# A change to a kernel

A Trainium2 kernel in raw Bass. Each change is traced through the code before it is run; then its result is given, and at the end why.

## The inputs

The reference program's inputs, by name, type and shape:

~~~text
x: float32 [3125, 96]
src: int32 [100000]
dst: int32 [100000]
edge_attr_16: float32 [100000, 16]
L0_gnn_bias1: float32 [96]
L0_gnn_bias2: float32 [96]
L0_gnn_gamma: float32 [96]
L0_gnn_beta: float32 [96]
L1_gnn_W_self1: float32 [96, 96]
L1_gnn_W_neigh1: float32 [96, 96]
L1_gnn_b1: float32 [96]
L1_gnn_W_self2: float32 [96, 96]
L1_gnn_W_neigh2: float32 [96, 96]
L1_gnn_b2: float32 [96]
L2_gnn_W1: float32 [96, 96]
L2_gnn_att_src1: float32 [96]
L2_gnn_att_dst1: float32 [96]
L2_gnn_b1: float32 [96]
L2_gnn_W2: float32 [96, 96]
L2_gnn_att_src2: float32 [96]
L2_gnn_att_dst2: float32 [96]
L2_gnn_b2: float32 [96]
L2_gnn_gn_weight: float32 [96]
L2_gnn_gn_bias: float32 [96]
L2_gnn_gn_mean_scale: float32 [96]
~~~

## The kernel

This version passes the check below. Parts that the changes do not touch are left out, as marked.

~~~python
from collections import namedtuple
from contextlib import ExitStack, contextmanager
import concourse.bass as bass
from concourse import mybir
F32, F16 = mybir.dt.float32, mybir.dt.float16
I32 = mybir.dt.int32
ALU = mybir.AluOpType
ACT = mybir.ActivationFunctionType
AX = mybir.AxisListType.X
P = 128
N = 3125
E = 100000
C = 96
NT = -(-N // P)
# ... lines 15 to 73 left out
def semaphores(nc, k, phase, names):
    held = namedtuple(phase, names)(*[nc.alloc_semaphore(f"{phase}_{n}") for n in names.split()])
    k.held.extend(held)
    return held
# ... lines 78 to 100 left out
def build_adjacency(nc, k, d, c):
    def sb(name, shape, dt):
        return c.enter_context(nc.sbuf_tensor(name, shape, dt))
# ... lines 104 to 198 left out
        chain = Chain(pool, pool_chain)
# ... lines 200 to 216 left out
    def _(dve):
        chain = Chain(dve, dve_chain)
# ... lines 219 to 237 left out
        for s in range(SLICES):
            dve.tensor_tensor(below[s].rearrange("p (s a b) -> p s a b", s=n, b=2),
                              bound[0:EP, :].rearrange("p (a b) -> p a b", b=2).unsqueeze(1).to_broadcast([EP, n, NW // 2, 2]),
                              sample[0:EP, s * n:(s + 1) * n, :].unsqueeze(2).to_broadcast([EP, n, NW // 2, 2]),
                              ALU.is_gt).then_inc(below_ready, 1)
# ... lines 243 to 290 left out
        chain(nc.vector.scalar_tensor_tensor(out=part_sum[:, :], in0=part_sum[:, :], scalar=C / 4, in1=part_sum[:, :],
                                             op0=ALU.mult, op1=ALU.mult))
# ... lines 293 to 413 left out
    def _(act):
# ... lines 415 to 418 left out
        nc.scalar.activation(dst_scaled, dst, ACT.Copy, scale=HALF * NT).then_inc(scaled_ready, 1)
# ... lines 420 to 431 left out
        def distances(load, q):
# ... lines 433 to 435 left out
            for w in range(QUAD):
                at = (q - quads(load)[0]) * QUAD + w
                nc.scalar.activation(distance[:, q % 2, w, :], codes_iota[:, FROM[-1]:CODES], ACT.Abs,
                                     bias=negative[:, load % 2, at:at + 1]).then_inc(distance_ready, 1)
        def one_hot(q):
# ... lines 441 to 443 left out
            nc.scalar.activation(hot_codes(q % 2, WT - 1), distance[:, q % 2, :, :], ACT.Relu, scale=-1 / HALF,
                                 bias=1.0).then_inc(act_hot_ready, 1)
# ... lines 446 to 449 left out
        for p in range(PAIRS):
# ... lines 451 to 455 left out
            nc.scalar.activation(k.ADJ[:, :, 2 * p * W:2 * (p + 1) * W].rearrange("p t (b o) -> p t b o", o=W),
                                 counts_of(2 * (p % HELD), 2), ACT.Copy, scale=UNIT).then_inc(stored, 1)
# ... lines 458 to 460 left out
        with act.If(again):
            act.sem_inc(g_stored, 1)
            with act.Fori(0, NW) as w:
                act.wait_ge(g_window_done, w + 1)
                nc.scalar.activation(k.ADJ[:, :, bass.ds(w * W, W)].unsqueeze(2),
                                     counts_of(0, 1), ACT.Copy, scale=UNIT).then_inc(g_stored, 1)
# ... lines 467 to 471 left out
CHUNK = 4
# ... lines 473 to 486 left out
def pe_aggregate(k, nc, pe, s, y, y_ready, reads, cols, after, drained=None, between=None):
# ... lines 488 to 510 left out
def act_high(nc, k, g, high, y):
    nc.scalar.activation(part(y, 0, g), tiles(k.H, g), ACT.Copy, scale=SCALE).then_inc(high, 1)
# ... lines 513 to 536 left out
def act_normalise_rows(nc, k, act, s, g):
    act.wait_ge(s.row_shift, g + 1)
    for t in range(g * G, (g + 1) * G):
        nc.scalar.activation(k.H[:, t, :], k.X[:, t, :], ACT.Relu, scale=k.row_scale[:, t:t + 1],
                             bias=k.row_shift[:, t:t + 1]).then_inc(s.normal, 1)
# ... lines 542 to 554 left out
def turn_tiles(nc, k, pe, tiles_turned, first, end):
    for t in range(first, end):
        a, z = turned_at(t)
        last = nc.tensor.transpose(flat(k.ps[0:C, :, :])[:, a:z], k.H[:, t, :], k.ident[:, :])
        if t % CHUNK == CHUNK - 1 or t == NT - 1:
            last.then_inc(tiles_turned, 1)
def measure(nc, k, dve, tiles_turned, measured, n):
    nodes = min(CHUNK * P, N - n * CHUNK * P)
    at = turned_at(n * CHUNK)[0]
    dve.wait_ge(tiles_turned, n + 1)
    dve.bn_stats(k.column_stats[:, n, :], flat(k.ps[0:C, :, :])[:, at:at + nodes]).then_inc(measured, 1)
# ... lines 566 to 568 left out
def convolutions(nc, k, d, c, block):
    s = semaphores(nc, k, "c1", "chain vectors columns centred clipped root value high "
                   "y_ready summed emptied in_clipped in_root factor h_ready tiles_turned measured var_h dev_h affine gated back")
    u = semaphores(nc, k, "c2", "value high y_ready summed emptied added biased next_high next_y " + ROW_NAMES)
    w = semaphores(nc, k, "weights", "loads turned copied")
    bias, bias2 = (k.work[:, n * C:(n + 1) * C] for n in range(2))
    gamma, beta, mean, var, less, dev, scale, shift = (k.columns[:, n:n + 1] for n in range(8))
# ... lines 576 to 586 left out
    def _(sp):
        load_rows(sp, [(bias, d.bias1), (bias2, d.bias2)], s.vectors)
# ... lines 589 to 594 left out
        sp.wait_ge(s.vectors, 2 * 16)
# ... lines 596 to 598 left out
    def _(dve):
        chain = Chain(dve, s.chain)
# ... lines 601 to 615 left out
        chain(nc.vector.scalar_tensor_tensor(out=k.dis[:, :], in0=k.out_deg[:, :], scalar=1.0, in1=k.out_norm,
                                             op0=ALU.min, op1=ALU.mult))
# ... lines 618 to 621 left out
        def finish(n, first, end):
# ... lines 623 to 626 left out
            for j in range(first, end):
                nc.vector.scalar_tensor_tensor(out=k.H[:, j, :], in0=k.H[:, j, :], scalar=k.in_norm[:, j:j + 1], in1=bias,
                                               op0=ALU.mult, op1=ALU.add).then_inc(s.h_ready, 1)
        spans = list(zip(range(len(FINISHED)), (0, *FINISHED), FINISHED))
        dve.wait_ge(s.vectors, 2 * 16)
        for j in range(NT):
# ... lines 633 to 642 left out
            for n, at in enumerate(BN_MEASURE_AT):
                if j == at:
                    measure(nc, k, dve, s.tiles_turned, s.measured, n)
        finish(*spans[-1])
        for n in range(len(BN_MEASURE_AT), NC + 1):
            measure(nc, k, dve, s.tiles_turned, s.measured, n)
        dve.wait_ge(s.columns, 2 * 16)
        dve.wait_ge(s.measured, NC + 1)
# ... lines 651 to 658 left out
        chain(dve.reciprocal(scale, dev))
        chain(dve.tensor_tensor(scale, scale, gamma, ALU.mult))
        nc.vector.scalar_tensor_tensor(out=shift, in0=less, scalar=scale, in1=beta, op0=ALU.mult, op1=ALU.add).then_inc(s.affine, 1)
# ... lines 662 to 691 left out
    def _(act):
# ... lines 693 to 704 left out
        def gate(g):
            if g >= 3:
                act.wait_ge(s.back, g - 2)
            for first, a, z in turned_spans(g * G, (g + 1) * G):
                last = nc.scalar.activation(gates[:, g % 3, (first - g * G) * P:(first - g * G) * P + z - a],
                                            flat(k.ps[0:C, :, :])[:, a:z], ACT.Sigmoid, scale=scale, bias=shift)
# ... lines 711 to 725 left out
    def _(pe):
        def turn(j):
            for at, first, end in BN_TURN_AT:
                if j == at:
# ... lines 730 to 732 left out
                    turn_tiles(nc, k, pe, s.tiles_turned, first, end)
        pe_aggregate(k, nc, pe, s, k.Y, s.y_ready, 2, ONE + 1, turn)
        pe.wait_ge(s.h_ready, NT - 1)
        turn_tiles(nc, k, pe, s.tiles_turned, (NC - 1) * CHUNK, NT - 1)
# ... lines 737 to 742 left out
        turn_tiles(nc, k, pe, s.tiles_turned, NT - 1, NT)
# ... lines 744 to 753 left out
def sage(nc, k, d, c, block):
    names = "high summed emptied agg_ready turned copied product added "
    s = semaphores(nc, k, "sg1", names + "chain inputs parts_ready total_ready bound bound_root weights relu biased")
    u = semaphores(nc, k, "sg2", names + "y_ready stored x_stored adj_stored " + ROW_NAMES)
# ... lines 758 to 788 left out
        chain = Chain(dve, s.chain)
# ... lines 790 to 847 left out
    def _(act):
# ... lines 849 to 855 left out
        def relu(g):
            act.wait_ge(s.added, G * (g + 1))
            nc.scalar.activation(tiles(k.H, g), tiles(k.H, g), ACT.Relu).then_inc(s.relu, 1)
# ... lines 859 to 874 left out
    def _(pe):
# ... lines 876 to 888 left out
        def step(v, w):
            def after(j):
                if j == 0 and v is s:
                    pe.wait_ge(s.parts_ready, 1)
                    nc.tensor.matmul(k.ps[:, PRODUCT, 0:1], k.ones[0:C, :], parts[:, 0:1], start=True,
                                     stop=True).then_inc(s.total_ready, 1)
                if 1 <= j <= NT:
                    turn(j - 1, v)
                if j == 2 and v is s:
                    pe.wait_ge(s.weights, 2)
                if j >= 2:
                    multiply(j - 2, v, w)
            return after
        first, second = step(s, w1), step(u, w2)
# ... lines 903 to 910 left out
def prepare_attention(nc, k, d, c, block, name, layer):
    first = layer == 0
    s = semaphores(nc, k, name, "chain turned copied leaked product emptied_d emptied_a exp_ready t_ready high_ready low_ready "
                   "sized ad_turned ad_copied ad_stored row_0 row_1 extremes ex_turned ex_diag ex_rows")
    weights = k.att_weights[layer]
    ext = k.ext
# ... lines 917 to 923 left out
    k.row_ready = s.row_0, s.row_1
# ... lines 925 to 929 left out
        return flat(k.ps[0:C, g % 2 * 2:g % 2 * 2 + 2, :])[:, 0:G * P]
    def products(g):
        return k.ps[:, 4 + g % 2, 0:G * (C + 2)].rearrange("p (t f) -> p t f", f=C + 2)
    @block.sync
    def _(sp):
        sp.wait_ge(s.ad_copied, 1)
        sp.dma_start(d.a_dst, HT[0][0:NT, 0:P]).then_inc(s.ad_stored, 16)
        sp.wait_ge(s.ad_stored, 16)
        for ch in range(2):
            load_destinations(k, d, sp, ch, k.row_ready[ch])
        if first:
            sp.wait_ge(k.residual_stored, NG * 16)
    @block.vector
    def _(dve):
        chain = Chain(dve, s.chain)
        def evict(g):
            dve.wait_ge(s.product, g + 1)
            dve.tensor_copy(group(k.a_d, g), products(g)[:, :, C + 1])
            dve.tensor_copy(group(k.a_s, g), products(g)[:, :, C]).then_inc(s.emptied_d, 1)
        def scaled(g):
            dve.wait_ge(s.emptied_a, g + 1)
            dve.wait_ge(s.exp_ready, 2 * (g + 1))
            if g == 0 and first:
                dve.wait_ge(k.residual_stored, NG * 16)
            if g == 0 and first:
                dve.wait_ge(s.turned, 2)
            for a in range(2):
                if g:
                    dve.wait_ge(s.low_ready, 2 * (g - 1) + a + 1)
                dve.tensor_tensor(scratch[a], tiles(k.Hg, g)[:, :, 0:BC], group(factors[a], g).unsqueeze(2).to_broadcast([P, G, BC]),
                                  ALU.mult).then_inc(s.t_ready, 1)
        def low(g):
            for a in range(2):
                dve.wait_ge(s.high_ready, 2 * g + a + 1)
                into = tiles(features[a], g)
                nc.vector.scalar_tensor_tensor(out=into[:, :, BC:2 * BC], in0=scratch[a], scalar=FEATURE_SCALE, in1=into[:, :, 0:BC],
                                               op0=ALU.mult, op1=ALU.subtract).then_inc(s.low_ready, 1)
        chain(dve.memset(k.Hg[:, :, C:C + 1], 1.0))
        if first:
            dve.wait_ge(k.adj_stored, NG * 16)
            adj = flat(k.ADJ[:, :, :])
            most = adj[:, 0:(NT - 1) * (NP + P)].rearrange("p (t q) -> p t q", q=NP + P)[:, :, 0:P]
            chain.later(dve.tensor_tensor(most, most, k.loops_h[:, :].unsqueeze(1).to_broadcast([P, NT - 1, P]), ALU.add))
            end = adj[:, (NT - 1) * (NP + P):NT * NP]
            chain.later(dve.tensor_tensor(end, end, k.loops_h[:, :], ALU.add))
        def leaky(g):
            dve.wait_ge(s.copied, g + 1)
            h = HT[g % len(HT)]
            nc.vector.scalar_tensor_tensor(out=h, in0=h, scalar=0.01, in1=h, op0=ALU.mult, op1=ALU.max).then_inc(s.leaked, 1)
        if not first:
            for g in range(len(HT)):
                leaky(g)
        for g in range(NG):
            evict(g)
            if g >= 2:
                low(g - 2)
            if g >= 1:
                scaled(g - 1)
                largest(dve, g - 1)
            if g == 0 and not first:
                leaky(NG - 1)
        dve.wait_ge(s.emptied_d, NG)
        chain.later(dve.tensor_scalar(k.s3[:, :], k.a_s[:, :], -1.0, None, ALU.mult))
        chain(dve.tensor_scalar(k.s2[:, :], k.a_d[:, :], -1.0, None, ALU.mult))
        chain.later(dve.tensor_tensor(k.s2[:, :], k.s2[:, :], k.a_d[:, :], ALU.max))
        chain.later(dve.tensor_reduce(ext[:, 0:1], k.a_s[:, :], axis=AX, op=ALU.max))
        chain.later(dve.tensor_reduce(ext[:, 1:2], k.s3[:, :], axis=AX, op=ALU.max))
        largest(dve, NG - 1)
        dve.wait_ge(s.sized, NG)
        chain.later(dve.tensor_reduce(ext[:, 3:4], size[:, :], axis=AX, op=ALU.max))
        chain(dve.tensor_reduce(ext[:, 2:3], k.s2[:, :], axis=AX, op=ALU.max))
        dve.tensor_scalar(ext[:, 3:4], ext[:, 3:4], SMALL / LARGEST, None, ALU.mult).then_inc(s.extremes, 1)
        low(NG - 2)
        scaled(NG - 1)
        chain.later(dve.tensor_scalar(k.a_s5[:, :], k.a_s[:, :], STEEP, None, ALU.mult))
        dve.wait_ge(s.ex_turned, 1)
        chain(dve.tensor_reduce(ext[0:4, 4:5], k.ps[0:4, 6, 0:P], axis=AX, op=ALU.max))
        dve.tensor_scalar(ext[0:4, 5:9], k.ident[0:4, 0:4], ext[0:4, 4:5], None, ALU.mult).then_inc(s.ex_diag, 1)
        low(NG - 1)
        dve.wait_ge(s.ex_rows, 1)
# ... lines 1010 to 1016 stand in the diff
            act.preload_act_table(ACT.Exp)
        def factor(g):
            act.wait_ge(s.emptied_d, g + 1)
            for a, scale in ((0, 1.0), (1, SLOPE)):
                nc.scalar.activation(group(factors[a], g), group(k.a_s, g), ACT.Exp, scale=scale).then_inc(s.exp_ready, 1)
        def empty(g):
            act.wait_ge(s.product, g + 1)
            nc.scalar.activation(tiles(k.Hg, g)[:, :, 0:C], products(g)[:, :, 0:C], ACT.Copy).then_inc(s.emptied_a, 1)
        def high(g):
            if g == 0 and first:
                act.wait_ge(k.x_stored, 16)
            for a in range(2):
                act.wait_ge(s.t_ready, 2 * g + a + 1)
                nc.scalar.activation(tiles(features[a], g)[:, :, 0:BC], scratch[a], ACT.Copy, scale=FEATURE_SCALE).then_inc(s.high_ready, 1)
        def normalised(g, out, function, scale, shift):
            for t, a, z in turned_spans(g * G, (g + 1) * G):
                last = nc.scalar.activation(out[:, (t - g * G) * P:(t - g * G) * P + z - a], flat(k.ps[0:C, :, :])[:, a:z],
                                            function, scale=scale, bias=shift)
            return last
        if not first:
            act.wait_ge(k.affine, 1)
            for g in range(len(HT)):
                normalised(g, HT[g], ACT.Identity, k.scale, k.shift).then_inc(s.copied, 1)
            act.preload_act_table(ACT.Exp)
        for g in range(NG):
            if first:
                act.wait_ge(s.turned, g + 1)
                if g >= 2:
                    act.wait_ge(s.product, g - 1)
                nc.scalar.activation(HT[g % 2], turned_banks(g), ACT.Copy).then_inc(s.copied, 1)
            elif g == 1:
                act.wait_ge(s.product, 1)
                normalised(NG - 1, HT[0], ACT.Identity, k.scale, k.shift).then_inc(s.copied, 1)
            if g >= 1:
                factor(g - 1)
                empty(g - 1)
            if g >= 2:
                high(g - 2)
        factor(NG - 1)
        empty(NG - 1)
        act.wait_ge(s.ad_turned, 1)
        nc.scalar.activation(HT[0][0:NT, 0:P], k.ps[0:NT, 2, 0:P], ACT.Copy).then_inc(s.ad_copied, 1)
        nc.scalar.activation(k.in_norm[:, :], k.a_d[:, :], ACT.Exp, scale=1 - SLOPE).then_inc(s.exp_ready, 1)
        high(NG - 2)
        high(NG - 1)
    @block.tensor
    def _(pe):
        def turn(g):
            pe.wait_ge(k.h_ready, G * (g + 1))
            if g >= 2:
                pe.wait_ge(s.copied, g - 1)
            for t in range(G):
                last = nc.tensor.transpose(turned_banks(g)[:, t * P:(t + 1) * P], k.H[:, g * G + t, :], k.ident[:, :])
            last.then_inc(s.turned, 1)
        def multiply(g):
            pe.wait_ge(s.copied if first else s.leaked, g + 1)
            if g >= 2:
                pe.wait_ge(s.emptied_d, g - 1)
                pe.wait_ge(s.emptied_a, g - 1)
            for t in range(G):
                last = nc.tensor.matmul(k.ps[:, 4 + g % 2, t * (C + 2):(t + 1) * (C + 2)], HT[g % len(HT)][:, t * P:(t + 1) * P],
                                        weights, start=True, stop=True)
            last.then_inc(s.product, 1)
        for g in range(NG + 1):
            if g < NG and first:
                turn(g)
            if g >= 1:
                multiply(g - 1)
        pe.wait_ge(s.emptied_d, NG)
        nc.tensor.transpose(k.ps[0:NT, 2, 0:P], k.a_d[:, :], k.ident[:, :]).then_inc(s.ad_turned, 1)
        pe.wait_ge(s.extremes, 1)
        nc.tensor.transpose(k.ps[0:4, 6, 0:P], ext[:, 0:4], k.ident[:, :]).then_inc(s.ex_turned, 1)
        pe.wait_ge(s.ex_diag, 1)
        nc.tensor.matmul(k.ps[:, 7, 0:4], k.ones[0:4, :], ext[0:4, 5:9], start=True, stop=True).then_inc(s.ex_rows, 1)
SLOPE = 0.2
NC = NT // CHUNK
REST = NT % CHUNK
SHIFT_STEPS, ROUND = 5, 6
# ... lines 1095 to 1106 stand in the diff
def load_back(k, d, sp):
    for g in range(NG):
        sp.dma_start(tiles(k.R, g), tiles(d.residual, g)).then_inc(k.r_back, 16)
        sp.dma_start(tiles(k.X, g), tiles(d.kept_x, g)).then_inc(k.x_back, 16)
def turn_chunk(k, d, sp, m, first=0, end=NG):
    for a in range(first, end):
        sp.dma_start(k.ADJ[:, a * G:(a + 1) * G, m * G * P:(m + 1) * G * P],
# ... lines 1114 to 1121 stand in the diff
        prob, odd, out_sb = (k.loose[:, n * CW:(n + m) * CW] for n, m in ((0, 2), (2, 1), (3, 1)))
        prob = prob.rearrange("p (a q) -> p a q", a=2)
        exp_v = k.x_memory[:, 0:3 * CW].rearrange("p (a q) -> p a q", a=3)
        vectors = c.enter_context(nc.sbuf_tensor(f"{name}_vectors", [P, 3 * CHUNK + G], F32))
        peak, u, v = (vectors[:, n * CHUNK:(n + 1) * CHUNK] for n in range(3))
        rz = vectors[:, 3 * CHUNK:]
        block = c.enter_context(nc.Block())
        diag = k.spare[:, 0:2 * CW].rearrange("p (a q) -> p a q", a=2)
        def cols(ch, n):
            return slice(ch * CW, ch * CW + n * P) if isinstance(ch, int) else bass.ds(ch * CW, n * P)
        def nodes(ch, n):
            return slice(ch * CHUNK, ch * CHUNK + n) if isinstance(ch, int) else bass.ds(ch * CHUNK, n)
        def exact_vector(dve):
            chain = Chain(dve, s.chain)
            def maxima(ch, n):
                acc = (k.ps[:, ACC, 0:n * P], odd[:, 0:n * P])
                dve.wait_ge(s.larger, ch * NT + 1)
                for e in range(2):
                    dve.tensor_scalar(acc[e], k.ADJ[:, e, cols(ch, n)], k.a_unit[:, e:e + 1], None, ALU.min).then_inc(s.larger, 1)
                def step(i, e):
                    dve.wait_ge(s.larger, ch * NT + i)
                    nc.vector.scalar_tensor_tensor(out=acc[e], in0=k.ADJ[:, bass.ds(i, 1), cols(ch, n)].rearrange("p a q -> p (a q)"),
                                                   scalar=k.a_unit[:, bass.ds(i, 1)], in1=acc[e], op0=ALU.min,
                                                   op1=ALU.max).then_inc(s.larger, 1)
                with dve.Fori(0, (NT - 3) // 2) as r:
                    for e in range(2):
                        step(r * 2 + (2 + e), e)
                step(NT - 1, 0)
                dve.wait_ge(s.larger, ch * NT + (NT + 1))
                dve.tensor_tensor(acc[1], acc[0], acc[1], ALU.max).then_inc(s.max_ready, 1)
            def shifts(ch, n):
                dve.wait_ge(s.max_turned, ch + 1)
                ad, pk, uu, vv = k.a_d[:, nodes(ch, n)], peak[:, 0:n], u[:, 0:n], v[:, 0:n]
                chain(dve.tensor_reduce(pk, k.ps[:, TURN, 0:n * P].rearrange("p (b q) -> p b q", q=P), axis=AX, op=ALU.max))
                chain(dve.tensor_scalar(pk, pk, k.unscale[:, 0:1], k.unscale[:, 1:2], ALU.mult, ALU.add))
                chain(dve.tensor_tensor(pk, pk, ad, ALU.add))
                chain(nc.vector.scalar_tensor_tensor(out=pk, in0=pk, scalar=SLOPE, in1=pk, op0=ALU.mult, op1=ALU.max))
                chain(dve.tensor_tensor(uu, ad, pk, ALU.subtract))
                nc.vector.scalar_tensor_tensor(out=vv, in0=ad, scalar=SLOPE, in1=pk, op0=ALU.mult,
                                               op1=ALU.subtract).then_inc(s.uv_ready, 1)
            def larger(ch, i, e, n):
                dve.wait_ge(s.exp_ready, ch * NT + (i + 1))
                bank = k.ps[:, EXPS[e], 0:n * P]
                dve.tensor_tensor(bank, bank, exp_v[:, e, 0:n * P], ALU.max).then_inc(s.small, 1)
            def probability(ch, i, e, n, wait=True):
                dve.wait_ge(s.small, ch * NT + (i + 1))
                if wait:
                    dve.wait_ge(s.used, ch * NT + (i - 1))
                nc.vector.scalar_tensor_tensor(out=prob[:, e % 2, 0:n * P], in0=k.ps[:, EXPS[e % len(EXPS)], 0:n * P], scalar=BIG,
                                               in1=k.ADJ[:, bass.ds(i, 1), cols(ch, n)].rearrange("p a q -> p (a q)"),
                                               op0=ALU.min, op1=ALU.mult).then_inc(s.prob_ready, 1)
            def probabilities(ch, n):
                larger(ch, 0, 0, n)
                for e in range(ROUND):
                    larger(ch, e + 1, (e + 1) % len(EXPS), n)
                    probability(ch, e, e, n, e >= 2)
                with dve.Fori(0, NT // ROUND - 1) as r:
                    for e in range(ROUND):
                        larger(ch, r * ROUND + (e + 1 + ROUND), (e + 1) % len(EXPS), n)
                        probability(ch, r * ROUND + (e + ROUND), e, n)
                probability(ch, NT - 1, 0, n)
            def write(ch, n):
                dve.wait_ge(s.out_turned, ch + 1)
                sums = k.ps[:, TURN, 0:n * (C + 1)].rearrange("p (b q) -> p b q", q=C + 1)
                chain(dve.reciprocal(rz[:, 0:n], sums[:, :, C]))
                out = k.H[:, nodes(ch, n), :]
                dve.tensor_tensor(out, sums[:, :, 0:C], rz[:, 0:n].unsqueeze(2).to_broadcast([P, n, C]), ALU.mult).then_inc(s.h_written, 1)
            ext = k.ext
            chain(dve.memset(k.Hg[:, :, C:C + 1], 1.0))
            chain(dve.tensor_scalar(k.a_s5[:, :], k.a_s[:, :], SLOPE, None, ALU.mult))
            chain(dve.tensor_tensor(ext[:, 7:8], ext[:, 16:17], ext[:, 17:18], ALU.add))
            chain(dve.tensor_scalar(ext[:, 7:8], ext[:, 7:8], 1e-20, None, ALU.max))
            chain(dve.tensor_scalar(k.unscale[:, 0:1], ext[:, 7:8], 2.0, None, ALU.mult))
            chain(nc.vector.scalar_tensor_tensor(out=k.unscale[:, 1:2], in0=ext[:, 7:8], scalar=-1.0, in1=ext[:, 17:18],
                                                 op0=ALU.mult, op1=ALU.subtract))
            chain(dve.reciprocal(ext[:, 5:6], k.unscale[:, 0:1]))
            chain(dve.tensor_scalar(k.a_unit[:, :], k.a_s[:, :], ext[:, 17:18], ext[:, 5:6], ALU.add, ALU.mult))
            chain(dve.tensor_scalar(k.a_unit[:, :], k.a_unit[:, :], 0.5, UNIT, ALU.add, ALU.mult))
            chain(dve.tensor_scalar(k.unscale[:, 0:1], k.unscale[:, 0:1], 1 / UNIT, None, ALU.mult))
            dve.sem_inc(s.larger, 1)
# ... lines 1202 to 1211 left out
            for n in range(NC + 1):
                measure(nc, k, dve, t.tiles_turned, t.measured, n)
        def exact_gpsimd(pool):
            for row_in in k.row_ready:
# ... lines 1216 to 1225 left out
        def exact_scalar(act):
            def exponentials(ch, n):
                act.wait_ge(s.rows_ready, ch + 1)
                for i in range(NT):
# ... lines 1230 to 1232 left out
                    nc.scalar.activation(k.ps[:, EXPS[e], 0:n * P], k.ps[:, ROWS_U, 0:n * P], ACT.Exp, bias=k.a_s[:, i:i + 1])
                    nc.scalar.activation(exp_v[:, e, 0:n * P], k.ps[:, ROWS_V, 0:n * P], ACT.Exp,
                                         bias=k.a_s5[:, i:i + 1]).then_inc(s.exp_ready, 1)
                act.wait_ge(s.used, (ch + 1) * NT)
# ... lines 1237 to 1240 left out
        def exact_tensor(pe):
# ... lines 1242 to 1257 left out
            def products(ch, n):
                for i in range(NT):
                    pe.wait_ge(s.prob_ready, ch * NT + (i + 1))
                    nc.tensor.matmul(k.ps[0:C + 1, OUT, 0:n * P], k.Hg[:, i, 0:C + 1], prob[:, i % 2, 0:n * P],
                                     start=i == 0, stop=i == NT - 1).then_inc(s.used, 1)
# ... lines 1263 to 1270 left out
            pe.wait_ge(s.h_written, NC + 1)
            turn_tiles(nc, k, pe, t.tiles_turned, 0, NT)
        WIDTH = G * P
        features = (k.G1, k.G2)
        dead, free_h = flat(k.Hg), flat(k.H[:, :, :])
        row = [k.spare[:, n * WIDTH:(n + 1) * WIDTH] for n in range(2)]
        parts = dead[:, 4 * 320:4 * 320 + G * 2 * BC].rearrange("p (t f) -> p t f", f=2 * BC)
        steps = NG * NT
        def mask_slots():
            slots = [(own[:, 320 * n:320 * (n + 1)], 0, steps) for n in range(OWN)]
            slots += [(dead[:, 320 * n:320 * (n + 1)], 0, steps) for n in range(4)]
            for at in range(NT * C - 320, -1, -320):
                slots.append((free_h[:, at:at + 320], 0, (at // (G * C) + 1) * NT))
            given, last = [], [-1] * len(slots)
            for n in range(2 * steps):
                x = n // 2
                m = min((m for m in range(len(slots)) if slots[m][1] <= x < slots[m][2]), key=lambda m: last[m])
                given.append((slots[m][0], last[m] + 1))
                last[m] = x
            return given[0::2], given[1::2]
        over_slots, under_slots = mask_slots()
        def step_of(x):
            return over_slots[x][0].bitcast(mybir.dt.bfloat16)
        def over_of(x):
            return over_slots[x][0].bitcast(F16)
        def under_of(x):
            return under_slots[x][0].bitcast(F16)
        def bank_of(j):
            return k.ps[:, (j + FIRST_BANK) % BANKS, :]
        def counts_of(x):
            ch, i = divmod(x, NT)
            return k.ADJ[:, i, ch * WIDTH:(ch + 1) * WIDTH]
        def small_sync(sp):
            for ch in range(2, NG):
                sp.wait_ge(t.step_ready, (ch - 1) * NT)
                load_destinations(k, d, sp, ch, (t.row_0, t.row_1)[ch % 2])
                if last:
                    sp.wait_ge(t.under_ready, (ch - 1) * NT)
                    turn_chunk(k, d, sp, ch - 2)
            if last:
                sp.wait_ge(t.under_ready, (NG - 1) * NT)
                turn_chunk(k, d, sp, NG - 2, 0, HELD_BACK)
                sp.wait_ge(t.used, NG * NT)
                load_back(k, d, sp)
            sp.wait_ge(t.row_0, 32)
            sp.wait_ge(t.row_1, 16)
        def small_vector(dve):
            def over(x):
                dve.wait_ge(t.step_ready, x + 1)
                dve.tensor_tensor(over_of(x), step_of(x), counts_of(x), ALU.min).then_inc(t.over_ready, 1)
            def under(x):
                dve.wait_ge(t.over_ready, x + 1)
                if under_slots[x][1]:
                    dve.wait_ge(t.used, under_slots[x][1])
                dve.tensor_tensor(under_of(x), counts_of(x), over_of(x), ALU.subtract).then_inc(t.under_ready, 1)
            def add(ch, q):
                j = ch * G + q
                dve.wait_ge(t.first_out, j + 1)
                dve.tensor_tensor(parts[:, q, :], parts[:, q, :], bank_of(j)[:, 2 * BC:4 * BC], ALU.add).then_inc(t.both_out, 1)
            def write(ch):
                out = tiles(k.H, ch)
                dve.wait_ge(t.both_out, (ch + 1) * G)
                dve.tensor_tensor(rz[:, 0:G], parts[:, :, C], parts[:, :, BC + C], ALU.add).then_inc(t.z_ready, 1)
                dve.tensor_tensor(out, parts[:, :, 0:C], parts[:, :, BC:BC + C], ALU.add).then_inc(t.sum_ready, 1)
                dve.wait_ge(t.z_ready, 2 * ch + 1)
                dve.reciprocal(rz[:, 0:G], rz[:, 0:G]).then_inc(t.z_ready, 1)
                dve.wait_ge(t.sum_ready, ch + 1)
                dve.wait_ge(t.z_ready, 2 * ch + 2)
                dve.tensor_tensor(out, out, rz[:, 0:G].unsqueeze(2).to_broadcast([P, G, C]), ALU.mult).then_inc(t.h_written, 1)
            over(0)
            for x in range(steps):
                ch, i = divmod(x, NT)
                drains = [q for q in range(G) if ch and DRAINED[q] == i]
                if drains:
                    under(x)
                    for q in drains:
                        add(ch - 1, q)
                if x + 1 < steps:
                    over(x + 1)
                if not drains:
                    under(x)
                if ch and i == DRAINED[G - 1] + 1:
                    write(ch - 1)
                if ch == NG - 1 and i in MEASURE_AT:
                    measure(nc, k, dve, t.tiles_turned, t.measured, MEASURE_AT.index(i))
            for q in range(G):
                add(NG - 1, q)
            write(NG - 1)
# ... lines 1359 to 1372 stand in the diff
                    act.wait_ge(t.h_written, ch)
                if q < G - 1:
                    act.wait_ge(t.bank_done, ch * (G - 1) + q + 1)
                else:
                    act.wait_ge(t.used, (ch + 1) * NT)
# ... lines 1378 to 1384 stand in the diff
            for q in range(G):
                first_out(NG - 1, q)
        def small_tensor(pe):
            def product(ch, i, q):
                j = ch * G + q
                x = ch * NT + i
                bank = bank_of(j)
                nc.tensor.matmul(bank[:, 0:2 * BC], over_of(x)[:, q * P:(q + 1) * P], features[0][:, i, :], start=i == 0, stop=False)
                return nc.tensor.matmul(bank[:, 2 * BC:4 * BC], under_of(x)[:, q * P:(q + 1) * P], features[1][:, i, :], start=False,
                                        stop=i == NT - 1)
            def use(ch, i, blocks):
                x = ch * NT + i
                pe.wait_ge(t.over_ready, x + 1)
                pe.wait_ge(t.under_ready, x + 1)
                for q in blocks:
                    j = ch * G + q
                    if i == 0 and j >= BANKS:
                        pe.wait_ge(t.both_out, j + 1 - BANKS)
                    end = product(ch, i, q)
                    if q == G - 1:
                        end.then_inc(t.used, 1)
                    elif i == NT - 1:
                        end.then_inc(t.bank_done, 1)
            for ch in range(NG):
                for q in range(G):
                    for i in range(AHEAD):
                        use(ch, i, [q])
                end = NT if ch < NG - 1 else NT - AHEAD
                for i in range(AHEAD, end):
                    use(ch, i, range(G))
                    if ch == NG - 1 and i >= TURN_FROM:
                        if i == TURN_FROM:
                            pe.wait_ge(t.h_written, NG - 1)
                        turn_tiles(nc, k, pe, t.tiles_turned, i - TURN_FROM, i - TURN_FROM + 1)
                for q in range(G):
                    for i in range(end, NT):
                        use(ch, i, [q])
            for n in range(NC // 2, NC - 1):
                pe.wait_ge(t.both_out, (NG - 1) * G + n - NC // 2 + 1)
                turn_tiles(nc, k, pe, t.tiles_turned, n * CHUNK, (n + 1) * CHUNK)
            pe.wait_ge(t.h_written, NG)
            turn_tiles(nc, k, pe, t.tiles_turned, (NC - 1) * CHUNK, NT)
        @block.sync
        def _(sp):
            for to, of in zip((k.mscale, k.gat_bias, k.norm_weight, k.norm_beta), (d.gn_mean_scale, b, d.gn_weight, d.gn_bias)):
                sp.dma_start(to, of.rearrange("(f a) -> f a", a=1)).then_inc(t.vectors, 16)
            wide = sp.value_load(k.wide[0:1, 0:1], min_val=0, max_val=1)
            with sp.If(wide):
                if last:
                    sp.wait_ge(s.h_written, NC + 1)
                    load_back(k, d, sp)
                    for m in range(NG - 1):
                        turn_chunk(k, d, sp, m, 0, NG if m < NG - 2 else HELD_BACK)
            with sp.Else():
                small_sync(sp)
            sp.wait_ge(t.vectors, 4 * 16)
        @block.vector
        def _(dve):
            wide = dve.value_load(k.wide[0:1, 0:1], min_val=0, max_val=1)
            with dve.If(wide):
                exact_vector(dve)
            with dve.Else():
                small_vector(dve)
        @block.gpsimd
        def _(pool):
            wide = pool.value_load(k.wide[0:1, 0:1], min_val=0, max_val=1)
            with pool.If(wide):
# ... lines 1452 to 1457 stand in the diff
            with act.Else():
                small_scalar(act)
        @block.tensor
        def _(pe):
            wide = pe.value_load(k.wide[0:1, 0:1], min_val=0, max_val=1)
            with pe.If(wide):
                exact_tensor(pe)
            with pe.Else():
                small_tensor(pe)
def graph_norm(nc, k, d, c, block, name):
    s = semaphores(nc, k, name, "chain var_h dev_h affine")
    mean, var, offset, unit, scale, shift, dev, less = (k.columns[:, n:n + 1] for n in range(4, 12))
    k.affine, k.scale, k.shift = s.affine, scale, shift
    @block.vector
    def _(dve):
        chain = Chain(dve, s.chain)
        chain.later(dve.tensor_scalar(unit, k.mscale, -1.0, None, ALU.mult))
        chain(dve.tensor_scalar(less, k.mscale, -1.0, 1.0, ALU.mult, ALU.add))
        chain.later(dve.tensor_tensor(less, less, k.gat_bias, ALU.mult))
        chain(dve.bn_aggr(k.columns[:, 4:6], k.column_stats.rearrange("p n e -> p (n e)")))
        chain.later(nc.vector.scalar_tensor_tensor(out=offset, in0=mean, scalar=unit, in1=less, op0=ALU.mult, op1=ALU.add))
        chain(dve.tensor_scalar(var, var, GN_EPS, None, ALU.add))
        chain(dve.tensor_tensor(mean, mean, offset, ALU.add))
        nc.vector.scalar_tensor_tensor(out=var, in0=mean, scalar=mean, in1=var, op0=ALU.mult, op1=ALU.add).then_inc(s.var_h, 1)
        dve.wait_ge(s.dev_h, 1)
        chain(dve.reciprocal(scale, dev))
        chain(dve.tensor_tensor(scale, scale, k.norm_weight, ALU.mult))
        nc.vector.scalar_tensor_tensor(out=shift, in0=offset, scalar=scale, in1=k.norm_beta, op0=ALU.mult,
                                       op1=ALU.add).then_inc(s.affine, 1)
    @block.scalar
    def _(act):
        act.preload_act_table(ACT.Sqrt)
        act.wait_ge(s.var_h, 1)
        nc.scalar.activation(dev, var, ACT.Sqrt).then_inc(s.dev_h, 1)
LEAK = 0.01
FILL = 28
def last_norm(nc, k, d, c, block):
    s = semaphores(nc, k, "last", "scaled raised bent rest added measured row_moments variance deviation row_scale row_factor row_shift "
                   "normal high y_ready unscaled summed emptied final stored")
    R = k.R
    held = flat(k.H[:, :, :])
    turned = [held[0:C, g * G * P:(g + 1) * G * P] for g in range(3)] + [k.spare[0:C, g * G * P:(g + 1) * G * P] for g in range(2)]
    row_stats = k.spare[:, 2 * G * P:2 * G * P + 6 * G].rearrange("p (t e) -> p t e", e=6)
    ENDS = (5, 10, 15, 20, 24, 25)
    AT_ONCE = 8
    def raised(g):
        return k.ps[:, 4 + g % 4, 0:G * C]
    def sums(j):
        return k.ps[:, j // 2 % BANKS, j % 2 * ONE:(j % 2 + 1) * ONE]
    @block.vector
    def _(dve):
        def bend(g):
            dve.wait_ge(s.bent, g + 1)
            dve.wait_ge(k.x_back, 16 * NG)
            dve.tensor_tensor(tiles(k.X, g), tiles(k.X, g), tiles(R, g), ALU.add).then_inc(s.rest, 1)
        def add(g):
            dve.wait_ge(s.rest, g + 1)
            nc.vector.scalar_tensor_tensor(out=flat(tiles(k.X, g)), in0=raised(g), scalar=LEAK, in1=flat(tiles(k.X, g)),
                                           op0=ALU.mult, op1=ALU.add).then_inc(s.added, 1)
        def statistics(g):
            dve.wait_ge(s.added, g + 1)
            if g >= 1:
                dve.wait_ge(s.row_moments, G * g)
            for t in range(G):
                dve.bn_stats(row_stats[:, t, :], k.X[:, g * G + t, :]).then_inc(s.measured, 1)
        def moments(g):
            for t in range(G):
                dve.wait_ge(s.measured, g * G + t + 1)
                dve.bn_aggr(k.moments[:, g * G + t, :], row_stats[:, t, :]).then_inc(s.row_moments, 1)
            row_variance(nc, k, dve, s, g)
        def scales(g):
            dve.wait_ge(s.deviation, g + 1)
            dve.reciprocal(group(k.row_dev, g), group(k.row_dev, g)).then_inc(s.row_factor, 1)
            dve.wait_ge(s.row_factor, g + 1)
            dve.tensor_tensor(group(k.row_scale, g), group(k.row_dev, g), group(k.dis, g), ALU.mult).then_inc(s.row_scale, 1)
            dve.wait_ge(s.row_scale, g + 1)
            nc.vector.scalar_tensor_tensor(out=group(k.row_shift, g), in0=tiles(k.moments, g)[:, :, 0], scalar=-1.0,
                                           in1=group(k.row_scale, g), op0=ALU.mult, op1=ALU.mult).then_inc(s.row_shift, 1)
        def low(g):
            dve.wait_ge(s.high, g + 1)
# ... lines 1538 to 1566 left out
    def _(act):
        def scaled(g):
            for t, a, z in turned_spans(g * G, (g + 1) * G):
                last = nc.scalar.activation(turned[g][:, (t - g * G) * P:(t - g * G) * P + z - a], flat(k.ps[0:C, :, :])[:, a:z],
                                            ACT.Identity, scale=k.scale, bias=k.shift)
            last.then_inc(s.scaled, 1)
        def bent(g):
            act.wait_ge(s.raised, g + 1)
            nc.scalar.activation(flat(tiles(R, g)), raised(g), ACT.Relu, scale=1 - LEAK).then_inc(s.bent, 1)
        def rows(g):
            act.wait_ge(s.row_shift, g + 1)
            for t in range(g * G, (g + 1) * G):
                nc.scalar.activation(R[:, t, :], k.X[:, t, :], ACT.Relu, scale=k.row_scale[:, t:t + 1],
                                     bias=k.row_shift[:, t:t + 1]).then_inc(s.normal, 1)
            act.wait_ge(s.normal, G * (g + 1))
            nc.scalar.activation(part(k.Y, 0, g), tiles(R, g), ACT.Copy, scale=SCALE).then_inc(s.high, 1)
# ... lines 1583 to 1652 left out
def network(nc, d):
    with ExitStack() as c:
        def sb(name, shape, dt):
            return c.enter_context(nc.sbuf_tensor(name, shape, dt))
# ... lines 1657 to 1681 left out
        scalars = sb("node_scalars", [P, 11, NT], F32)
# ... lines 1683 to 1687 left out
        k.s1, k.s2, k.s3, k.in_norm, k.in_deg, k.inv_deg, k.dis, k.a_s, k.a_s5, k.a_unit, k.a_d = (
# ... lines 1689 to 1693 left out
        k.ext = sb("extremes", [P, 18], F32)
        k.wide = sb("wide", [1, 1], I32)
# ... lines 1696 to 1709 left out
        k.adj_turned = semaphores(nc, k, "adj", " ".join(f"turned_{m}" for m in range(NG)))
        k.r_back, k.x_back = semaphores(nc, k, "back", "r x")
# ... lines 1712 to 1744 left out
~~~

## The check

Each version is built for the chip and then run in the instruction-level simulator with its race detector on. The run must end, and the outputs must be finite and agree with the reference within bounds. A version can fail by a data race, a semaphore race, a deadlock, NaN or inf, wrong values, a read of memory that it has not written, or a refusal by the build. The simulator fills memory that was never written with NaN and refuses most reads of bytes that still belong to an earlier tile. The race detector takes semaphore waits and drains, with what follows from them, as order. Queue order serves between TensorE's matmuls and transposes, except in the row-tile case below; on another engine it does not order a compute instruction's write after an earlier compute instruction's read, whatever the distance. It also counts as data races, when nothing orders them, two engines on one PSUM bank and 32-partition quadrant, reads included; two matmuls from different row tiles of one tiling mode into one bank and quadrant; and two Pool instructions in which different Q7 cores both read or both write the same 16 partitions, the cores being counted from each operand's start partition. A wait on an engine's compute instruction covers its earlier compute instructions. Most reads of SBUF or PSUM bytes last written under another tensor's name are refused, padding included.

## Change 1, to the kernel above

~~~diff
--- before.py
+++ after.py
@@ -1010,7 +1010,7 @@
         chain.later(dve.tensor_copy(ext[:, 16:18], k.ps[:, 7, 0:2]))
         chain.later(dve.tensor_scalar(ext[0:1, 9:10], k.ps[0:1, 7, 3:4], SMALL / LARGEST * SMALLEST, BIG, ALU.is_lt, ALU.mult))
         chain(dve.tensor_reduce(ext[0:1, 0:1], k.ps[0:1, 7, 0:4], axis=AX, op=ALU.max))
-        chain(dve.tensor_scalar(k.wide[0:1, 0:1], ext[0:1, 0:1], ext[0:1, 9:10], SMALL, ALU.max, ALU.is_gt))
+        chain(dve.tensor_scalar(k.wide[0:1, 0:1], ext[0:1, 0:1], ext[0:1, 9:10], FORCED, ALU.max, ALU.is_gt))
     @block.scalar
     def _(act):
         if first:
@@ -1095,12 +1095,13 @@
 ACC, TURN, ROWS_U, ROWS_V, OUT, OTHER_OUT = 0, 1, 2, 3, 6, 0
 EXPS = (4, 5, 7)
 SMALL = 6.0
+FORCED = -1.0
 LARGEST, SMALLEST = 16.0, 0.25
 FEATURE_SCALE = 8.0
 STEEP = 1e30
 BANKS, FIRST_BANK = 8, 4
 AHEAD = 3
-OWN = 3
+OWN, UNBRANCHED = 3, 2
 DRAINED = (2, 2, 4, 6, 8)
 TURN_FROM, MEASURE_AT, MEASURED_EARLY = 10, (18, 22), 2
 HELD_BACK = 4
@@ -1114,8 +1115,8 @@
                      d.kept_adj[a * G * P:(a + 1) * G * P, m * G * P:(m + 1) * G * P], transpose=True).then_inc(k.adj_turned[m], 16)
 def attend(nc, k, d, name, b, last=False):
     with ExitStack() as c:
-        t = semaphores(nc, k, name, "chain step_ready over_ready under_ready used bank_done first_out both_out z_ready sum_ready "
-                       "h_written row_0 row_1 exact_larger vectors tiles_turned measured")
+        t = semaphores(nc, k, name, "chain exact_max over_ready under_ready used bank_done first_out both_out z_ready sum_ready "
+                       "h_written row_0 row_1 exact_larger step_ready vectors tiles_turned measured")
         exact_names = "chain max_ready max_turned uv_ready diag_ready rows_ready exp_ready prob_ready used out_copied out_turned small h_written larger"
         s = namedtuple(name + "_exact", exact_names)(*t[0:len(exact_names.split())])
         own = c.enter_context(nc.sbuf_tensor(f"{name}_masks", [P, OWN * 320], F32))
@@ -1359,14 +1360,14 @@
             for n in range(MEASURED_EARLY, NC + 1):
                 measure(nc, k, dve, t.tiles_turned, t.measured, n)
             dve.wait_ge(t.h_written, NG)
+        def step(act, x):
+            ch, i = divmod(x, NT)
+            if i == 0:
+                act.wait_ge(k.row_ready[ch] if ch < 2 else (t.row_0, t.row_1)[ch % 2], 16 * max(ch // 2, 1))
+            if over_slots[x][1]:
+                act.wait_ge(t.used, over_slots[x][1])
+            nc.scalar.activation(step_of(x), row[ch % 2], ACT.Relu, bias=k.a_s5[:, i:i + 1], scale=STEEP).then_inc(t.step_ready, 1)
         def small_scalar(act):
-            def step(x):
-                ch, i = divmod(x, NT)
-                if i == 0:
-                    act.wait_ge(k.row_ready[ch] if ch < 2 else (t.row_0, t.row_1)[ch % 2], 16 * max(ch // 2, 1))
-                if over_slots[x][1]:
-                    act.wait_ge(t.used, over_slots[x][1])
-                nc.scalar.activation(step_of(x), row[ch % 2], ACT.Relu, bias=k.a_s5[:, i:i + 1], scale=STEEP).then_inc(t.step_ready, 1)
             def first_out(ch, q):
                 j = ch * G + q
                 if ch and q == 0:
@@ -1378,7 +1379,8 @@
                 nc.scalar.activation(parts[:, q, :], bank_of(j)[:, 0:2 * BC], ACT.Copy, scale=k.in_norm[:, j:j + 1]).then_inc(t.first_out, 1)
             for x in range(steps):
                 ch, i = divmod(x, NT)
-                step(x)
+                if x >= UNBRANCHED:
+                    step(act, x)
                 for q in range(G):
                     if ch and DRAINED[q] == i:
                         first_out(ch - 1, q)
@@ -1452,6 +1454,8 @@
                 exact_gpsimd(pool)
         @block.scalar
         def _(act):
+            for x in range(UNBRANCHED):
+                step(act, x)
             wide = act.value_load(k.wide[0:1, 0:1], min_val=0, max_val=1)
             with act.If(wide):
                 exact_scalar(act)
~~~

### Trace

1. The diff, hunk by hunk.
 - Hunk 1: the last `tensor_scalar` of the attention preparation compares against `FORCED` instead of `SMALL`. It writes `k.wide[0:1, 0:1]`.
 - Hunk 2: adds `FORCED = -1.0` and `UNBRANCHED = 2`. `OWN` stays 3.
 - Hunk 3: the semaphore list of `attend` gets `exact_max` at index 1, and `step_ready` moves behind `exact_larger`. One more semaphore per call.
 - Hunk 4: `step` becomes a function of `(act, x)` outside `small_scalar`. It reads `row[ch % 2]` (`k.spare`) and `k.a_s5`, and writes `step_of(x)`.
 - Hunk 5: `small_scalar` skips `step` for x below 2.
 - Hunk 6: ScalarE issues steps 0 and 1 before its `value_load` and `If`, on both branches.

2. Branch value. The instruction computes `max(ext[0:1, 0:1], ext[0:1, 9:10]) > -1.0`. `ext[0:1, 9:10]` is the result of `is_lt` times `BIG`, so it is 0 or `BIG` and never negative. The maximum is at least 0, and 0 > -1 holds. `k.wide` is 1 for all data, so every engine takes `If(wide)`: `exact_vector`, `exact_gpsimd`, `exact_scalar` and `exact_tensor` run. The result is still meant to be right, by the exact route.

3. Semaphore list. The exact names number 14: chain, max_ready, max_turned, uv_ready, diag_ready, rows_ready, exp_ready, prob_ready, used, out_copied, out_turned, small, h_written, larger.
 - The new t list at indices 0 to 13 is chain, exact_max, over_ready, under_ready, used, bank_done, first_out, both_out, z_ready, sum_ready, h_written, row_0, row_1, exact_larger.
 - `s.max_ready` is now `t.exact_max`, and `s.larger` is still index 13.
 - `t.step_ready` is index 14, outside the alias range. Could the two early increments on `t.step_ready` satisfy an exact wait? In the old list index 1 was both `step_ready` and `max_ready`, and they could have. With index 14 they cannot.
 - `vectors`, `tiles_turned` and `measured` are reached by name, so the shift does not disturb them. The total count of semaphores depends on lines left out; the Trainium skill page "Trainium Architecture — The Big Picture" gives 256 per core, and growth is one per call.

4. Waits inside the hoisted steps. For x = 0: `ch, i = 0, 0`, so ScalarE waits on `k.row_ready[0]` for `16 * max(0, 1)` = 16. The preparation's sync queue runs `load_destinations(k, d, sp, ch, k.row_ready[ch])` for ch 0 and 1, so the wait is met. For x = 1: i = 1, no row wait.
 - Slots: n = 0 picks own slot 0 for `over_slots[0]` with `last[0] + 1` = 0. n = 1 picks own slot 1 for `under_slots[0]`. n = 2 picks own slot 2 for `over_slots[1]`, again with 0. So `if over_slots[x][1]` is false for both, and `t.used` (aliased to `s.diag_ready`) is not waited on.
 - Destinations are `own[:, 0:320]` and `own[:, 640:960]`. Each holds 640 two-byte elements, equal to WIDTH = 5 * 128. The exact routines printed do not touch `own`. Does a hoisted write trample an exact buffer? No: only `dead` and `free_h` overlap with `k.Hg` and `k.H`, and two steps stay inside `OWN` = 3.

5. Small branch under hunk 5. `small_scalar` would continue at x = 2 after two increments, and `over(x)` waits for `x + 1`. The count would still match: `over(0)` waits 1, `over(2)` waits 3. This branch is not taken in this version.

6. Reads of the hoisted steps on the exact branch. The instruction is `nc.scalar.activation(step_of(x), row[ch % 2], ACT.Relu, bias=k.a_s5[:, i:i + 1], scale=STEEP)`. It reads `k.a_s5[:, 0:1]` for x = 0 and `k.a_s5[:, 1:2]` for x = 1. Who else touches those bytes in this block?
 - `exact_vector` starts with `chain(dve.memset(k.Hg[:, :, C:C + 1], 1.0))`, then `chain(dve.tensor_scalar(k.a_s5[:, :], k.a_s[:, :], SLOPE, None, ALU.mult))`. That writes all 25 columns, columns 0 and 1 included.
 - What orders VectorE's write after ScalarE's reads? Before the write VectorE does its `value_load`, its `If` and the memset with its own chain semaphore. None waits on `t.step_ready` or on anything else ScalarE raises.
 - What orders it the other way? ScalarE waits only on `k.row_ready[0]`, raised by a DMA issued in the preparation. So no order exists in either direction.
 - In the code before the change, ScalarE's first read of `k.a_s5` on this branch was in `exponentials`, behind `act.wait_ge(s.rows_ready, ch + 1)`, which comes downstream of VectorE. The hoisted steps stand ahead of that wait.
 The architecture page of the Trainium skill says engines run in parallel and synchronise only through semaphores. The pair is a read and a write of the same SBUF bytes on two engines with no semaphore between them.

7. Second place: `row[0]` is `k.spare[:, 0:640]`, and `diag` is `k.spare[:, 0:2 * CW]`, the same tensor from column 0. The writer of `diag` stands in lines left out. The printed route to it runs `max_ready`, `max_turned`, `uv_ready`, and ScalarE has no part in the printed lines of it. Whether a second race lies there depends on unseen lines; step 6 does not need it.

8. Other failures. Could the race lead to NaN or wrong values first? The masks in `own` are not consumed on the exact branch, and VectorE's `k.a_s5` ends as the same `a_s * SLOPE` either way, so values stay right. No wait can starve: the one added wait has its increment in the preparation. The operands are the same SBUF activations as before, legal for ScalarE.

9. Weighing. The branch is forced for all data, and on it steps 0 and 1 read `k.a_s5` while `exact_vector` rewrites it. The missing order holds on every schedule, in each `attend` call, and is fully visible. The semaphore aliasing and the slot choice both close. A data race on `k.a_s5`, possibly joined by one on `k.spare`, is the expected first report.

Verdict before the run: it fails with a data race (chance of passing: 4 in 100).

### Result

The version failed with a data race.

~~~text
RaceCondition: Single-core race (core 0)
WRITE(node_scalars) without proper synchronization with prior op READ(node_scalars) which is Activation instruction #540, but this WRITE is only synchronized with Activation instructions through #539.
Prior Instruction I-11200 : ACT Activation wait:S[prep1_row_0]>=16 out=[dt.bfloat16@gat1_masks_set:[[1920, 128], [1, 640]]] in=[dt.float32@y_sb_set+2450:[[3922, 128], [1, 640]], dt.float32@node_scalars_set+200:[[275, 128], [1, 1]], 1000000000000000000000000000000, 0] func=ActivationFunctionType.Relu  update:S[gat1_step_ready]++1
Current Instruction I-9855 : DVE TensorScalarPtr wait:S[gat1_chain]>=1 out=[dt.float32@node_scalars_set+200:[[275, 128], [1, 25]]] in=[dt.float32@node_scalars_set+175:[[275, 128], [1, 25]], 0.2] op0=AluOpType.mult reverse0=False op1=AluOpType.bypass reverse1=False apply_transpose=False is_tensor_scalar_addr=False is_scalar_tensor_tensor=False is_tensor_tensor_scan=False negate_second_output=False  update:S[gat1_chain]++1
~~~

## Trying a fix

Step 6 found it. Activation #540 is `step(act, 0)`, reading one column at 200, the start of `k.a_s5`; the VectorE write covers 200 to 224 and knows ScalarE only through #539. `exact_vector` needs a wait for both steps; Pool gets one for step 7's `k.spare`.

~~~diff
--- before.py
+++ after.py
@@ -1190,4 +1190,5 @@
             ext = k.ext
             chain(dve.memset(k.Hg[:, :, C:C + 1], 1.0))
+            dve.wait_ge(t.step_ready, UNBRANCHED)
             chain(dve.tensor_scalar(k.a_s5[:, :], k.a_s[:, :], SLOPE, None, ALU.mult))
             chain(dve.tensor_tensor(ext[:, 7:8], ext[:, 16:17], ext[:, 17:18], ALU.add))
@@ -1214,4 +1215,5 @@
                 measure(nc, k, dve, t.tiles_turned, t.measured, n)
         def exact_gpsimd(pool):
+            pool.wait_ge(t.step_ready, UNBRANCHED)
             for row_in in k.row_ready:
                 pool.wait_ge(row_in, 16)
~~~

ScalarE raises `t.step_ready` to 2 before its branch, and the semaphore lies outside the exact aliases, so both waits end and cover the two reads. VectorE's later work, and whatever follows from it, is then ordered too. The Pool wait covers a possible early write of `diag`. The remaining risk is a second fault in the left-out exact lines, which this run reaches for the first time. Chance of passing: 86 in 100.

The patched version passed the check.

The run confirms that the pair on `k.a_s5` is ordered, with both hoisted steps kept ahead of the branch; the patched version was not run on a chip. The VectorE wait cures the fault and gives up the overlap of `exact_vector`'s later work with those two reads. The Pool wait guards against left-out lines, was not tested alone and may be redundant. That this run reaches the exact lines "for the first time" was likewise a guess.

## Why change 1 failed

The deciding rule: a write must be ordered after another engine's earlier read of the same bytes, and the check takes semaphore waits and drains, with what follows from them, as order. The architecture page of the Trainium skill agrees that engines synchronise only through semaphores. Before the change, ScalarE's first printed read of `k.a_s5` on the exact branch stood behind `s.rows_ready`, which the trace takes to be downstream of VectorE's write; the lines that raise it are left out.

The missing order is real on a chip too. Yet the printed exact code never reads the masks in `own`, and `k.a_s5` ends as `a_s * SLOPE` in either order, so wrong outputs are unlikely; not run.

The trace in hindsight. The forecast of the change was right, and step 6 decided it. The counts of steps 3 and 4 hold: 14 exact names, `step_ready` at index 14, slots 0 and 2 of `own`, 640 elements each. Step 7 rested on left-out writers of `diag`. The first result names no such pair, and the patched version holds Pool back, so whether a second race lay there stays open. Step 3 left the semaphore total open, and the run got past the build, so it fitted. The message names `gat1` only, so the claim of step 9 for each `attend` call is likely but was not shown.

To carry over. When work is moved ahead of a branch so that it runs on both sides, check each of its reads against what the other engines, and off TensorE its own engine, overwrite on the side that did not contain it, and each of its writes against what they read or write there; in PSUM, also check its reads against what the other engines read in the same bank and quadrant. For each such pair find the order that the code needs, by a wait or a drain or by what follows from them.
